# A change to a kernel

A Trainium2 kernel in raw Bass. Each change is traced through the code before it is run; then its result is given, and at the end why.

## The inputs

From the reference program:

~~~python
kernel_name = 'mk_adaln_d1_jaxref_r8_82b141'
~~~

The reference program's inputs, by name, type and shape:

~~~text
L0_attn_hidden_states: float32 [1, 1024, 512]
L0_attn_q_weight: float32 [512, 512]
L0_attn_q_scale: float32 [512]
L0_attn_k_weight: float32 [128, 512]
L0_attn_k_scale: float32 [128]
L0_attn_v_weight: float32 [128, 512]
L0_attn_v_scale: float32 [128]
L0_attn_o_weight: float32 [512, 512]
L0_attn_o_scale: float32 [512]
L0_ffn_gate_w: float32 [16, 512]
L0_ffn_w_gate_up: float32 [16, 256, 512]
L0_ffn_w_down: float32 [16, 512, 128]
L0_ffn_shared_w_gate_up: float32 [1024, 512]
L0_ffn_shared_w_down: float32 [512, 512]
L0_c: float32 [1, 512]
L0_wmod: float32 [512, 3072]
~~~

## The kernel

This version passes the check below. Parts that the changes do not touch are left out, as marked.

~~~python
import concourse.bass as bass
from concourse import mybir
from contextlib import ExitStack
P = 128
S = 1024
D = 512
KC = D // P
TT = S // P
HALF = 512
NH, NKV, DH = 32, 8, 16
G = NH // NKV
KV = NKV * DH
QK_TILES = (D + KV) // P
PARTS = 3
Q_PARTS_OF = (3, 2, 1)
KROWS = sum(Q_PARTS_OF) * DH
AROWS = KROWS + PARTS
E, I, TOPK = 16, 128, 2
SI = 512
TILES = (TOPK * S - E) // P + E
PARTS_OUT = 32 * QK_TILES
LN_EPS = 1e-5
MAX_BANKS = 3
HALF_UNITS = G * (TT // 2) * 2
# ... lines 25 to 30 stand in the diff
MOD_ROWS = {2: 0, 5: 1}
Y_RING = 4
def build(nc, x, wqkv, wo, qk_scale, v_scale, o_scale, gate, wgu, wd, sgu, sd, c, wmod, out):
# ... lines 34 to 37 left out
    wmod_k = wmod.rearrange("(k p) n -> p k n", p=P)
    ctx = ExitStack()
    with ctx:
        def sb(name, shape, dt=f32):
            return ctx.enter_context(nc.sbuf_tensor(name, shape, dt))
        def sem(name):
            return ctx.enter_context(nc.semaphore(name))
        q_parts_d = nc.dram_tensor("q_parts_d", [NKV, PARTS, DH, G, S], bf16).ap()
        k_parts_d = nc.dram_tensor("k_parts_d", [PARTS, KV, S], bf16).ap()
        o_d = nc.dram_tensor("o_d", [NKV, 2, G, 2 * DH, HALF], f32).ap()
        inv_d = nc.dram_tensor("inv_d", [NKV, 2, G, HALF], f32).ap()
        rows_d = nc.dram_tensor("rows_d", [TILES * P, D], f32).ap()
        moe_d = nc.dram_tensor("moe_d", [TILES * P, D], f32).ap()
        wgu_sb = sb("wgu_sb", [P, E, KC * 2 * I])
        r1 = sb("r1", [P, 12288])
        r2 = sb("r2", [P, TT * D])
        r3 = sb("r3", [P, TT * D])
        rx = sb("rx", [P, TT * D])
        sgu_sb = sb("sgu_sb", [P, KC, 2 * SI])
        r5 = sb("r5", [P, KC * D])
        tmp = sb("tmp", [P, 3, D])
        rows = sb("rows", [P, 3, D])
        c_bc = sb("c_bc", [P, KC, P])
        ident = sb("ident", [P, P])
        identb = sb("identb", [P, P], bf16)
# ... lines 63 to 75 stand in the diff
        q_ring = r1[:, 0:4096].bitcast(bf16).rearrange("p (b f h n) -> p b f h n", b=2, f=2, h=G)
        k_all = r1[:, 4096:8192].bitcast(bf16).rearrange("p (h n) -> p h n", h=NKV)
        ov = r1[:, 8192:9216].rearrange("p (b n) -> p b n", b=2)
        vg = r1[:, 9216:9728].rearrange("p (b t n) -> p b t n", b=2, t=TT)
# ... lines 80 to 82 left out
        wd_sb = r1[:, 0:8192].rearrange("p (e n) -> p e n", e=E)
        h2T = r1[:, 8192:12288].rearrange("p (k n) -> p k n", k=KC)
        h2 = r3[:].rearrange("p (t n) -> p t n", n=D)
# ... lines 86 to 98 left out
        c_si = sb("c_si", [P, KC])
        mcol = sb("mcol", [P, 4, KC])
# ... lines 101 to 125 left out
        tile_no = rt[0:1, 416:416 + TILES]
        tile_cmp = tmp[0:1, 2, 0:TILES * E].rearrange("p (j e) -> p j e", e=E)
        tile_e = mxh[0:1, :, 0:TILES]
        tile_ei = sb("tile_ei", [1, TILES], i32)
        ps = ctx.enter_context(nc.psum_tensor("ps", [P, 8, HALF], f32))
# ... lines 131 to 136 stand in the diff
        h_t, hT_ready, qkv_mm, qkv_read = sem("h_t"), sem("hT_ready"), sem("qkv_mm"), sem("qkv_read")
        parts_ready, v_ready, v_ones = sem("parts_ready"), sem("v_ready"), sem("v_ones")
        parts_out = [sem("parts_out0"), sem("parts_out1")]
        k_in = sem("k_in")
        q_in = [[sem(f"q_in{b}{h}") for h in range(2)] for b in range(2)]
        max_row_in = [sem("max_row_in0"), sem("max_row_in1")]
        k_ones, identb_ready = sem("k_ones"), sem("identb_ready")
        max_slot, max_read = sem("max_slot"), sem("max_read")
        max_cols, max_parts = sem("max_cols"), sem("max_parts")
        scores, probs_ready, pv_done = sem("scores"), sem("probs_ready"), sem("pv_done")
        o_read, vg_ready = sem("o_read"), sem("vg_ready")
        o_out = [sem("o_out0"), sem("o_out1")]
        o_in = [[sem(f"o_in{b}{h}") for h in range(2)] for b in range(2)]
        sums_in = [sem("sums_in0"), sem("sums_in1")]
        inv_out = [sem("inv_out0"), sem("inv_out1")]
        inv_ready = sem("inv_ready")
        wgu_in, sgu_in, wd_in, sd_in = sem("wgu_in"), sem("sgu_in"), sem("wd_in"), sem("sd_in")
        gate_in, x2_in, zero_ready, zero_out = sem("gate_in"), sem("x2_in"), sem("zero_ready"), sem("zero_out")
        oT_ready, o_mm, o_mm_read, z_ready = sem("oT_ready"), sem("o_mm"), sem("o_mm_read"), sem("z_ready")
        z_scaled, x_added = sem("z_scaled"), sem("x_added")
        h2_ready, h2_t, h2T_ready, logits = sem("h2_ready"), sem("h2_t"), sem("h2T_ready"), sem("logits")
        shift_ready, exp_ready, hot_ready, ranks = sem("shift_ready"), sem("exp_ready"), sem("hot_ready"), sem("ranks")
        pos_ready, rows_out, tile_ready = sem("pos_ready"), sem("rows_out"), sem("tile_ready")
        s_gu, s_silu, s_act, s_down = (sem(n) for n in ("s_gu", "s_silu", "s_act", "s_down"))
        xs_in = [sem("xs_in0"), sem("xs_in1")]
        x_tr, xT_ready, gu_mm, sg_ready = sem("x_tr"), sem("xT_ready"), sem("gu_mm"), sem("sg_ready")
        act_ready, act_tr, actT_ready = sem("act_ready"), sem("act_tr"), sem("actT_ready")
        dn_mm, y_ready = sem("dn_mm"), sem("y_ready")
        y_out = [sem("y_out0"), sem("y_out1")]
# ... lines 166 to 172 stand in the diff
                return n - (n > 2)
            return g * len(PERIOD) + (n - 1)
# ... lines 175 to 206 stand in the diff
                for n in Q_PARTS_OF:
                    sp.dma_start(q_ring[row:row + n * DH, par, half],
                                 q_parts_d[bass.ds(g, 1), 0:n, :, :, cols].rearrange("g a d h n -> (g a d) h n"))\
                        .then_inc(q_in[par][half], 16)
                    row += n * DH
            def load_max(g, par, half):
                sp.wait_ge(max_parts, g * 2 + half + 1)
                sp.dma_start(q_ring[KROWS:AROWS, par, half].rearrange("p h n -> p (h n)"), mparts[:, half, :])\
# ... lines 215 to 221 left out
            def load_o(g, par, half):
# ... lines 223 to 228 left out
                sp.dma_start(sums[:, half, :],
                             o_d[bass.ds(g, 1), half, :, DH, :].rearrange("g h (c n) -> (g h) c n", n=DH))\
                    .then_inc(sums_in[half], 16)
            def load_inv(g, par, half):
                sp.wait_ge(inv_ready, g * 2 + half + 1)
                sp.dma_start(inv_d[bass.ds(g, 1), half].rearrange("g h (c n) -> (g h c) n", n=DH), sums[:, half, :])\
                    .then_inc(inv_out[half], 16)
                sp.wait_ge(mod_mm, 6)
                sp.wait_ge(inv_out[half], g * 16 + 16)
                rows64 = slice(par * G * DH, (par + 1) * G * DH)
                sp.dma_start(inv[rows64, bass.ds(chunk_of(g, par), 1), half * HALF:(half + 1) * HALF]
# ... lines 240 to 256 stand in the diff
                    load_o(g - 1, 1 - par, 1)
                load_max(g, par, 1)
                if not first:
                    load_inv(g - 1, 1 - par, 1)
                if loads:
                    sp.wait_ge(scores, g * 32 + 16)
                    load_q(g + 2, par, 0)
# ... lines 264 to 281 left out
            sp.wait_ge(pv_done, NKV * 16)
# ... lines 283 to 288 left out
            def load_rows(j, b):
                sp.dma_start(xs[:, b, :], rows_d[bass.ds(j * P, P), :]).then_inc(xs_in[b], 16)
# ... lines 291 to 296 left out
            j = TILES - 3
# ... lines 298 to 302 left out
            sp.wait_ge(out_done, 16 * TT)
        @block.gpsimd
        def _(pool):
# ... lines 306 to 313 stand in the diff
                                    pattern=[[1, P]], channel_multiplier=-1).then_inc(consts, 1)
            nc.gpsimd.iota(rev[:], pattern=[[-1, E]], base=E, channel_multiplier=0,
# ... lines 316 to 338 stand in the diff
                pool.dma_start(wgu_sb[:, bass.ds(g * 2, 2), :], wgu[:, bass.ds(g * 2, 2), :]).then_inc(wgu_in, 16)
            def divide(g, par):
                m = g // 2 if isinstance(g, int) else (g - par) // 2
                rows64 = slice(par * G * DH, (par + 1) * G * DH)
                for half in range(2):
                    if half == 0:
                        pool.wait_ge(vg_ready, min(g + 2, NKV) if isinstance(g, int) else g + 2)
                    else:
                        pool.wait_ge(oT_ready, g * 2 + 1)
                    pool.wait_ge(o_in[par][half], g // 2 * 32 + 32 if isinstance(g, int) else (g - par) * 16 + 32)
# ... lines 349 to 357 stand in the diff
                    pool.wait_ge(oT_ready, i * 4 + (2 * par + 2))
                    group_v(i * 2 + (par + 2), par)
            divide(NKV - 2, 0)
            pool.wait_ge(oT_ready, 2 * NKV - 2)
            divide(NKV - 1, 1)
            for t in range(TT):
                pool.wait_ge(z_ready, t + 1)
                if t == 0:
                    pool.wait_ge(oT_ready, 2 * NKV)
                    pool.wait_ge(x2_in, 32)
                else:
                    pool.wait_ge(x_added, t)
                nc.gpsimd.tensor_tensor(h2[:, t, :], h2[:, t, :], rows[:, 0, :], ALU.mult).then_inc(z_scaled, 1)
# ... lines 371 to 376 stand in the diff
                    nc.gpsimd.indirect_dma_start(
                        out=rows_d, out_offset=bass.IndirectOffsetOnAxis(ap=pos[:, k, t:t + 1], axis=0),
                        in_=h2[:, t, :], in_offset=None).then_inc(rows_out, 16)
            pool.wait_ge(y_out[0], 16 * ((TILES + 1) // 2))
            pool.wait_ge(y_out[1], 16 * (TILES // 2))
            for t in range(TT):
                if t >= Y_RING:
                    pool.wait_ge(out_ready, t - Y_RING + 1)
                for k in range(TOPK):
                    nc.gpsimd.indirect_dma_start(
                        out=y_in[:, t % Y_RING, k, :], out_offset=None, in_=moe_d,
                        in_offset=bass.IndirectOffsetOnAxis(ap=pos[:, k, t:t + 1], axis=0))\
                        .then_inc(got_y[t % Y_RING], 16)
        @block.scalar
        def _(act):
            act.wait_ge(c_in, 16)
            nc.scalar.activation(c_si[:], c_sb[:], ACT.Silu).then_inc(c_ready, 1)
# ... lines 394 to 408 stand in the diff
            nc.scalar.activation(signw_o, signw_o, ACT.Sign).then_inc(sign_ready, 1)
            for n in range(2 * QK_TILES):
                act.wait_ge(qkv_mm, n + 1)
                if n == 0:
                    act.wait_ge(scales_ready, 1)
                if n >= 2:
# ... lines 415 to 423 stand in the diff
                    act.wait_ge(o_out[half], g * 16)
                nc.scalar.activation(ov[:, half, :], ps[:, 4, :], ACT.Copy).then_inc(o_read, 1)
            def group(g, first=False):
                for s in range(16):
                    for i in range(2):
# ... lines 429 to 431 left out
                        nc.scalar.activation(probs[:, (2 * s + i) % 4, :],
                                             ps[:, 2 * i:2 * i + 2, :].rearrange("p b n -> p (b n)"),
                                             ACT.Exp, scale=DH ** -0.5).then_inc(probs_ready, 1)
# ... lines 435 to 449 left out
            def modulate(half):
                for k in range(KC):
                    n = half * KC + k
                    act.wait_ge(h2_t, n + 1)
                    nc.scalar.activation(h2T[:, k, half * HALF:(half + 1) * HALF], ps[:, 4 + n % 2, :], ACT.Identity,
                                         bias=mcol[:, 2, k:k + 1], scale=mcol[:, 3, k:k + 1]).then_inc(h2T_ready, 1)
# ... lines 456 to 476 left out
            def copy_act(j, b, first=False):
# ... lines 478 to 480 left out
                nc.scalar.activation(actT[:, b, :], ps[:, b, 0:P], ACT.Copy).then_inc(actT_ready, 1)
            def copy_y(j, b, first=False):
# ... lines 483 to 485 left out
                nc.scalar.activation(y_sb[:, b, :], ps[:, 6 + b, :], ACT.Copy).then_inc(y_ready, 1)
                act.wait_ge(y_ready, j + 1)
                act.dma_start(moe_d[bass.ds(j * P, P), :], y_sb[:, b, :]).then_inc(y_out[b], 16)
# ... lines 489 to 504 left out
            for t in range(TT):
                act.wait_ge(got_y[t % Y_RING], 32 * (t // Y_RING + 1))
                y0 = y_in[:, t % Y_RING, 0, :]
                nc.scalar.activation(y0, y0, ACT.Copy, scale=wcol[:, 0, t:t + 1]).then_inc(y0_ready, 1)
        @block.vector
        def _(dve):
            linked = [0]
            def link(ins):
                linked[0] += 1
                ins.then_inc(dve_chain, 1)
                dve.wait_ge(dve_chain, linked[0])
# ... lines 516 to 521 left out
            z, za, zm = tmp[:, 0, :], tmp[:, 1, :], tmp[:, 2, :].bitcast(i32)
# ... lines 523 to 525 left out
            for h in range(2):
# ... lines 527 to 529 left out
                V.tensor_scalar(rstd[:, 4 * h:4 * h + 4], mv[:, 4 * h:4 * h + 4, 1], LN_EPS, None, ALU.add)\
                    .then_inc(var_ready, 1)
                dve.wait_ge(std_ready, h + 1)
                link(V.reciprocal(rstd[:, 4 * h:4 * h + 4], rstd[:, 4 * h:4 * h + 4]))
# ... lines 534 to 554 stand in the diff
                if n >= 2:
                    dve.wait_ge(parts_out[n % 2], 32 * (n // 2))
                st = parts_st[:, n % 2]
                link(V.tensor_copy(st[:, 0, :], v))
                link(V.tensor_tensor(v, v, st[:, 0, :], ALU.subtract))
# ... lines 560 to 569 stand in the diff
                nan_to_num(z, za, zm)
# ... lines 571 to 594 stand in the diff
                    bank = ps[:, 5 + n % MAX_BANKS, :]
                    if kind == "unit":
                        half, u = divmod(u, HALF_UNITS)
# ... lines 598 to 614 stand in the diff
                step(1, V.tensor_tensor(mxc, pairs[:, :, 0], pairs[:, :, 1], ALU.max))
                step(2, V.tensor_scalar(mcols[:, 0, :], mxc, -1.0, None, ALU.mult))
                step(3, V.scalar_tensor_tensor(out=mrest[:, 0, :], in0=mxc, scalar=-1.0, in1=mcols[:, 0, :],
                                               op0=ALU.mult, op1=ALU.subtract))
                step(4, V.tensor_copy(mcols[:, 1, :], mrest[:, 0, :]))
                V.tensor_tensor(mcols[:, 2, :], mrest[:, 0, :], mcols[:, 1, :], ALU.subtract).then_inc(max_cols, 1)
            def read_parts(g, half, before_it, bank, wait_sent):
                if wait_sent:
                    dve.wait_ge(max_row_in[half], g * 16)
                V.tensor_copy(mparts[:, half, :], bank[0:PARTS * 16, 0:P]).then_inc(max_parts, 1)
                dve.wait_ge(max_parts, g * 2 + half + 1)
                V.sem_inc(max_read, 1)
# ... lines 627 to 643 stand in the diff
                if t == TT // 2:
                    dve.wait_ge(oT_ready, 2 * NKV)
                z = h2[:, t, :]
                dve.wait_ge(o_mm, t + 1)
                V.tensor_tensor(z, ps[:, t % 3, :], rows[:, 2, :], ALU.mult).then_inc(o_mm_read, 1)
# ... lines 649 to 651 left out
                nan_to_num(z, za, zm)
                V.sem_inc(z_ready, 1)
            def variance(t):
                dve.wait_ge(x_added, t + 1)
                norm_stats(t)
                V.tensor_scalar(rstd[:, t:t + 1], mv[:, t, 1:2], LN_EPS, None, ALU.add).then_inc(var_ready, 1)
            def norm(t):
                dve.wait_ge(std_ready, 3 + t)
                link(V.reciprocal(rstd[:, t:t + 1], rstd[:, t:t + 1]))
                V.scalar_tensor_tensor(out=shift[:, t:t + 1], in0=mv[:, t, 0:1], scalar=-1.0, in1=rstd[:, t:t + 1],
                                       op0=ALU.mult, op1=ALU.mult).then_inc(norm_ready, 1)
# ... lines 663 to 669 left out
            def shared_mult(n):
                half, i = divmod(n, KC)
                dve.wait_ge(s_silu, n + 1)
                V.tensor_tensor(asT[:, i, half * HALF:(half + 1) * HALF], tmp[:, n % 2, :],
                                ps[:, 6 * (1 - n % 2) + 1, :], ALU.mult).then_inc(s_act, 1)
            shared_mult(0)
            dve.wait_ge(consts, 7)
# ... lines 677 to 682 stand in the diff
            dve.wait_ge(exp_ready, 1)
            link(V.tensor_reduce(col[:, 1, :], pr, AX, ALU.add))
            link(V.reciprocal(col[:, 1, :], col[:, 1, :]))
            link(V.tensor_tensor(pr, pr, bc(col[:, 1, :]), ALU.mult))
            link(V.memset(hot, 0.0))
            for k in range(TOPK):
                link(V.tensor_reduce(col[:, 2 + k, :], pr, AX, ALU.max))
                link(V.tensor_tensor(cand, pr, bc(col[:, 2 + k, :]), ALU.is_equal))
                link(V.tensor_tensor(cand, cand, rev[:].unsqueeze(1).to_broadcast([P, TT, E]), ALU.mult))
# ... lines 692 to 696 left out
            V.tensor_tensor(both, hot[:, 0], hot[:, 1], ALU.add).then_inc(hot_ready, 1)
# ... lines 698 to 750 left out
            for t in range(TT):
# ... lines 752 to 754 left out
                link(V.scalar_tensor_tensor(out=z, in0=y[:, 1, :], scalar=wcol[:, 1, t:t + 1], in1=ps[:, t, :],
                                            op0=ALU.mult, op1=ALU.add))
                link(V.tensor_tensor(z, z, y[:, 0, :], ALU.add))
                link(V.tensor_tensor(z, z, rows[:, 1, :], ALU.mult))
                V.tensor_tensor(x_sb[:, t, :], x_sb[:, t, :], z, ALU.add).then_inc(out_ready, 1)
                dve.wait_ge(out_ready, t + 1)
        @block.tensor
        def _(pe):
# ... lines 763 to 803 stand in the diff
                else:
                    pe.wait_ge(qkv_read, u - 1)
                o = ps[:, 2 + u % 2, :]
                if m < QK_TILES:
                    w = D if m == 0 else (m - 1) * P
                    for k in range(KC):
                        last = mm(o, signw[:, k, w:w + P], hT[:, k, half * HALF:(half + 1) * HALF], k, KC)
                else:
                    for t in range(4):
                        for k in range(KC):
# ... lines 814 to 830 stand in the diff
                    if first and (kind, u) == ("transpose", 1):
                        continue
                    if not first:
                        pe.wait_ge(max_read, slots_before(g, n) + (1 - MAX_BANKS))
                    elif n >= MAX_BANKS:
                        pe.wait_ge(max_read, slots_before(g, n - MAX_BANKS) + (n != 5))
                    bank = ps[:, 5 + n % MAX_BANKS, :]
                    if kind == "unit":
                        half, v = divmod(u, HALF_UNITS)
                        hd, t, kh = v // TT, half * (TT // 2) + (v // 2) % (TT // 2), v % 2
                        if v == 0:
                            pe.wait_ge(q_in[par][half], q_loads(g, par))
                        T.matmul(bank, q_ring[0:KROWS, par, half, hd, (t % 4) * P:(t % 4 + 1) * P],
                                 keys(g, 0, KROWS, kh * HALF, HALF), start=True, stop=True).then_inc(max_slot, 1)
                    else:
                        pe.wait_ge(max_cols, (g * 2 if u else g * 2 + 1))
                        T.matmul(bank[0:PARTS * 16, 0:P], mcols.rearrange("p a n -> p (a n)"),
                                    identb[:], start=True, stop=True).then_inc(max_slot, 1)
            def keys(g, row, rows_, col, n):
                return k_all[row:rows_, bass.ds(g, 1), col:col + n].rearrange("p a n -> p (a n)")
            def q_loads(g, par):
                per = 16 * len(Q_PARTS_OF)
# ... lines 853 to 876 left out
            def group(g, par, first=False, last=False):
# ... lines 878 to 901 left out
                        slots(1)
                slots(len(PERIOD) - done)
# ... lines 904 to 910 stand in the diff
                group(i * 2 + 2, 0)
            group(NKV - 1, 1, last=True)
            pv(NKV - 1, 1, 15)
            pe.wait_ge(sign_ready, 2)
            for t in range(TT):
                if t % 4 == 0:
                    pe.wait_ge(oT_ready, 2 * NKV - 1 + t // 4)
                if t >= 3:
                    pe.wait_ge(o_mm_read, t - 2)
                for m in range(KC):
                    last = mm(ps[:, t % 3, :], oT[:, m, t * P:(t + 1) * P], signw_o[:, m, :], m, KC)
                last.then_inc(o_mm, 1)
            pe.wait_ge(gate_in, 16)
            pe.wait_ge(sgu_in, 16)
# ... lines 925 to 985 left out
            def transpose_act(j, b, first=False):
# ... lines 987 to 989 left out
                T.transpose(ps[:, b, 0:P], act_sb[:, b, :], ident[:]).then_inc(act_tr, 1)
# ... lines 991 to 1034 left out
            pe.wait_ge(xT_ready, TILES)
            pe.wait_ge(act_ready, TILES)
            pe.wait_ge(actT_ready, TILES)
            pe.wait_ge(y_ready, TILES)
# ... lines 1039 to 1075 left out
~~~

## The check

Each version is built for the chip and then run in the instruction-level simulator with its race detector on. The run must end, and the outputs must be finite and agree with the reference within bounds. A version can fail by a data race, a semaphore race, a deadlock, NaN or inf, wrong values, a read of memory that it has not written, or a refusal by the build. The simulator fills memory that was never written with NaN and refuses most reads of bytes that still belong to an earlier tile.

## Change 1, to the kernel above

~~~diff
--- before.py
+++ after.py
@@ -25,6 +25,7 @@
 PERIOD = ([("unit", n) for n in (0, 1)] + [("transpose", 1)] + [("unit", n) for n in range(2, HALF_UNITS + 2)]
           + [("transpose", 0)] + [("unit", n) for n in range(HALF_UNITS + 2, 2 * HALF_UNITS)])
 LEAD = 46
+FIRST_UNITS = 7
 assert len(PERIOD) % MAX_BANKS == 0
 BIG = 1e6
 MOD_COLS = {0: 0, 1: 1, 3: 2, 4: 3}
@@ -63,13 +64,16 @@
         before = sb("before", [P, P])
         ones = sb("ones", [P, P])
         x_sb = rx[:].rearrange("p (t n) -> p t n", n=D)
-        wmod_ring = r1[:, 0:4096].rearrange("p (b k n) -> p b k n", b=2, k=KC)
-        signw = r1[:, 4096:7168].rearrange("p (k n) -> p k n", k=KC)
-        absw = r1[:, 7168:10240].rearrange("p (k n) -> p k n", k=KC)
+        wgu_flat = wgu_sb[:].rearrange("p e n -> p (e n)")
+        wmod_sb = wgu_flat[:, 4096:16384].rearrange("p (k n) -> p k n", k=KC)
+        signw = sgu_sb[:].rearrange("p k n -> p (k n)")[:, 0:3072].rearrange("p (k n) -> p k n", k=KC)
+        absw = r1[:, 0:3072].rearrange("p (k n) -> p k n", k=KC)
         absw_o = r1[:, 10240:12288].rearrange("p (k n) -> p k n", k=KC)
         v_sb = r1[:, 10240:12288].rearrange("p (t h n) -> p t h n", t=TT, h=NKV)
         zq = r1[:, 8704:9728].rearrange("p (b n) -> p b n", b=2)
-        parts_st = r1[:, 7168:8704].bitcast(bf16).rearrange("p (b a n) -> p b a n", b=2, a=PARTS)
+        parts_st = wgu_flat[:, 1024:2560].bitcast(bf16).rearrange("p (b a n) -> p b a n", b=2, a=PARTS)
+        mod_row = wgu_flat[0:1, 2560:3584].rearrange("p (b n) -> p b n", b=2)
+        sum_row = r1[0:1, 8704:8704 + D + KV]
         signw_o = r5[:].rearrange("p (k n) -> p k n", k=KC)
         xn = r2[:].rearrange("p (t n) -> p t n", n=D)
         hT = r3[:].rearrange("p (k n) -> p k n", k=KC)
@@ -131,6 +135,7 @@
         w_in, wo_in, small_in, c_in = (sem(n) for n in ("w_in", "wo_in", "small_in", "c_in"))
         x_in = [sem(f"x_in{n}") for n in range(TT // 2)]
         wmod_in = [sem("wmod_in0"), sem("wmod_in1")]
+        row_out, cols_mm, o_scaled = sem("row_out"), sem("cols_mm"), sem("o_scaled")
         consts, abs_ready, sign_ready, c_ready = (sem(n) for n in ("consts", "abs_ready", "sign_ready", "c_ready"))
         scales_ready, w_sums, mod_mm, mod_read = sem("scales_ready"), sem("w_sums"), sem("mod_mm"), sem("mod_read")
         var_ready, std_ready, xn_ready, norm_ready = (sem(n) for n in ("var_ready", "std_ready", "xn_ready", "norm_ready"))
@@ -166,7 +171,7 @@
         got_y = [sem(f"got_y{n}") for n in range(Y_RING)]
         y0_ready = sem("y0_ready")
         out_ready, out_done = sem("out_ready"), sem("out_done")
-        dve_chain, act_chain = sem("dve_chain"), sem("act_chain")
+        dve_chain, max_chain = sem("dve_chain"), sem("max_chain")
         block = ctx.enter_context(nc.Block())
         def slots_before(g, n):
             if isinstance(g, int) and g == 0:
@@ -175,32 +180,19 @@
         @block.sync
         def _(sp):
             sp.dma_start(c_sb[:], c).then_inc(c_in, 16)
-            for h in range(2):
+            def load_x(h):
                 for t in range(4 * h, 4 * h + 4, 2):
                     sp.dma_start(x_sb[:, t:t + 2, :], x_t[:, t:t + 2, :]).then_inc(x_in[t // 2], 16)
-                if h == 0:
-                    sp.dma_start(signw, wqkv).then_inc(w_in, 16)
-            for j in range(2):
-                sp.dma_start(wmod_ring[:, j], wmod_k[:, :, j * D:(j + 1) * D]).then_inc(wmod_in[j], 16)
+            load_x(0)
+            sp.dma_start(wmod_sb[:, :, 0:2 * D], wmod_k[:, :, 0:2 * D]).then_inc(wmod_in[0], 16)
+            sp.dma_start(signw, wqkv).then_inc(w_in, 16)
+            load_x(1)
             sp.dma_start(qk_sc[:], qk_scale).then_inc(small_in, 16)
             sp.dma_start(v_sc[:], v_scale.partition_broadcast(P)).then_inc(small_in, 16)
             sp.dma_start(rows[:, 2, :], o_scale.partition_broadcast(P)).then_inc(small_in, 16)
             sp.dma_start(signw_o, wo).then_inc(wo_in, 16)
+            sp.dma_start(wmod_sb[:, :, 2 * D:], wmod_k[:, :, 2 * D:]).then_inc(wmod_in[1], 16)
             sp.dma_start(gate_sb[:], gate).then_inc(gate_in, 16)
-            for j in range(2, 4):
-                sp.wait_ge(mod_mm, j - 1)
-                sp.dma_start(wmod_ring[:, j % 2], wmod_k[:, :, j * D:(j + 1) * D]).then_inc(wmod_in[j % 2], 16)
-            for n in range(2 * QK_TILES):
-                m, half = divmod(n, 2)
-                cols = slice(half * HALF, (half + 1) * HALF)
-                sp.wait_ge(parts_ready, n + 1)
-                for b in range(2):
-                    r = slice(b * G * DH, (b + 1) * G * DH)
-                    dst = (k_parts_d[:, r, cols].rearrange("a p n -> p a n") if m == 0 else
-                           q_parts_d[2 * (m - 1) + b, :, :, :, cols].rearrange("a d h n -> (d h) a n"))
-                    sp.dma_start(dst, parts_st[r, n % 2]).then_inc(parts_out[n % 2], 16)
-            for b in range(2):
-                sp.wait_ge(parts_out[b], PARTS_OUT)
             def load_q(g, par, half):
                 cols = slice(half * HALF, (half + 1) * HALF)
                 row = 0
@@ -240,17 +232,34 @@
                              .rearrange("p a n -> p (a n)"),
                              inv_d[bass.ds(g, 1), half].rearrange("g h n -> (g h) n").unsqueeze(1)
                              .to_broadcast([G, DH, HALF])).then_inc(o_in[par][half], 16)
-            sp.wait_ge(mod_mm, 6)
-            row = 0
-            for part, n in enumerate(Q_PARTS_OF):
-                for _ in range(n):
-                    sp.dma_start(k_all[row:row + DH], k_parts_d[part].rearrange("(h d) n -> d h n", d=DH))\
-                        .then_inc(k_in, 16)
-                    row += DH
-            for g in range(2):
-                for half in range(2):
-                    load_q(g, g, half)
+            for n in range(2 * QK_TILES):
+                m, half = divmod(n, 2)
+                cols = slice(half * HALF, (half + 1) * HALF)
+                sp.wait_ge(parts_ready, n + 1)
+                for b in range(2):
+                    r = slice(b * G * DH, (b + 1) * G * DH)
+                    dst = (k_parts_d[:, r, cols].rearrange("a p n -> p a n") if m == 0 else
+                           q_parts_d[2 * (m - 1) + b, :, :, :, cols].rearrange("a d h n -> (d h) a n"))
+                    sp.dma_start(dst, parts_st[r, n % 2]).then_inc(parts_out[n % 2], 16)
+                if n == 1:
+                    sp.wait_ge(parts_out[0], 32)
+                    sp.wait_ge(parts_out[1], 32)
+                    row = 0
+                    for part, copies in enumerate(Q_PARTS_OF):
+                        for _ in range(copies):
+                            sp.dma_start(k_all[row:row + DH], k_parts_d[part].rearrange("(h d) n -> d h n", d=DH))\
+                                .then_inc(k_in, 16)
+                            row += DH
+                if n == 3:
+                    sp.wait_ge(w_sums, 1)
+                    for b in range(2):
+                        sp.wait_ge(parts_out[b], 64)
+                        load_q(0, 0, b)
+            for b in range(2):
+                sp.wait_ge(parts_out[b], PARTS_OUT)
             load_max(0, 0, 0)
+            for half in range(2):
+                load_q(1, 1, half)
             def group(g, par, first=False, last=False, loads=True):
                 if not first:
                     store_o(g - 1, 1)
@@ -306,8 +315,9 @@
             nc.gpsimd.memset(ident[:], 0.0).then_inc(consts, 1)
             nc.gpsimd.memset(before[:], 1.0).then_inc(consts, 1)
             nc.gpsimd.memset(ones[:], 1.0).then_inc(consts, 1)
-            nc.gpsimd.memset(wgu_sb[:, 0, 0:D], 0.0).then_inc(zero_ready, 1)
             pool.wait_ge(consts, 3)
+            nc.gpsimd.memset(k_all[KROWS:AROWS, :, :], 1.0).then_inc(k_ones, 1)
+            pool.wait_ge(k_ones, 1)
             nc.gpsimd.affine_select(out=ident[:], in_=ident[:], compare_op=ALU.not_equal, fill=1.0, base=0,
                                     pattern=[[-1, P]], channel_multiplier=1).then_inc(consts, 1)
             nc.gpsimd.affine_select(out=before[:], in_=before[:], compare_op=ALU.is_gt, fill=0.0, base=0,
@@ -316,23 +326,21 @@
                            allow_small_or_imprecise_dtypes=True).then_inc(consts, 1)
             nc.gpsimd.iota(tile_no, pattern=[[1, TILES]], base=0, channel_multiplier=0,
                            allow_small_or_imprecise_dtypes=True).then_inc(consts, 1)
-            pool.wait_ge(zero_ready, 1)
-            pool.wait_ge(consts, 6)
+            pool.wait_ge(consts, 7)
             nc.gpsimd.tensor_copy(identb[:], ident[:]).then_inc(identb_ready, 1)
             pool.wait_ge(w_sums, 2)
             pool.wait_ge(identb_ready, 1)
             nc.gpsimd.memset(v_sb[:, :, :, DH:2 * DH], 1.0).then_inc(v_ones, 1)
-            pool.dma_start(rows_d.rearrange("(t p) n -> p t n", p=P),
-                           wgu_sb[:, 0:1, 0:D].to_broadcast([P, TILES, D])).then_inc(zero_out, 16)
+            pool.wait_ge(mod_mm, 6)
+            pool.wait_ge(v_ones, 1)
+            nc.gpsimd.memset(c_bc[:], 0.0).then_inc(zero_ready, 1)
+            pool.wait_ge(qkv_mm, 2 * QK_TILES + 2)
+            pool.dma_start(sgu_sb[:], sgu).then_inc(sgu_in, 16)
             for b in range(2):
                 pool.wait_ge(parts_out[b], PARTS_OUT)
-            pool.wait_ge(mod_mm, 6)
-            pool.wait_ge(v_ones, 1)
-            nc.gpsimd.memset(k_all[KROWS:AROWS, :, :], 1.0).then_inc(k_ones, 1)
-            pool.dma_start(sgu_sb[:], sgu).then_inc(sgu_in, 16)
+            pool.wait_ge(mod_read, 3)
+            pool.wait_ge(zero_ready, 1)
             pool.wait_ge(v_ready, 2)
-            pool.wait_ge(k_ones, 1)
-            pool.wait_ge(zero_out, 16)
             def group_v(g, par):
                 nc.gpsimd.tensor_copy(vg[:, par], v_sb[:, :, bass.ds(g, 1), :].rearrange("p t a n -> p t (a n)"))\
                     .then_inc(vg_ready, 1)
@@ -349,9 +357,16 @@
                     o = oT[rows64, bass.ds(m, 1), half * HALF:(half + 1) * HALF].rearrange("p a n -> p (a n)")
                     nc.gpsimd.tensor_tensor(o, o, inv[rows64, bass.ds(m, 1), half * HALF:(half + 1) * HALF]
                                             .rearrange("p a n -> p (a n)"), ALU.mult).then_inc(oT_ready, 1)
+            def zero_rows(first, count):
+                pool.dma_start(rows_d[bass.ds(first * P, count * P), :].rearrange("(t p) n -> p t n", p=P),
+                               c_bc[:].rearrange("p k n -> p (k n)").unsqueeze(1).to_broadcast([P, count, D]))\
+                    .then_inc(zero_out, 16)
             group_v(0, 0)
             group_v(1, 1)
+            per = TILES // (KC - 1)
+            zero_rows(per * (KC - 1), TILES - per * (KC - 1))
             with pool.Fori(0, KC - 1) as i:
+                zero_rows(i * per, per)
                 for par in range(2):
                     divide(i * 2 + par, par)
                     pool.wait_ge(pv_done, i * 32 + (par + 1) * 16)
@@ -371,6 +386,7 @@
                 pool.wait_ge(z_scaled, t + 1)
                 nc.gpsimd.tensor_tensor(x_sb[:, t, :], x_sb[:, t, :], h2[:, t, :], ALU.add).then_inc(x_added, 1)
             pool.wait_ge(pos_ready, 1)
+            pool.wait_ge(zero_out, 16 * KC)
             pool.wait_ge(h2_ready, TT)
             for t in range(TT):
                 for k in range(TOPK):
@@ -394,15 +410,22 @@
             act.wait_ge(c_ready, 1)
             nc.scalar.activation(c_bc[:], c_si[:].unsqueeze(2).to_broadcast([P, KC, P]), ACT.Copy)\
                 .then_inc(c_ready, 1)
+            def copy_row(dst, src):
+                nc.scalar.activation(dst, src, ACT.Copy).then_inc(row_out, 1)
             for h in range(2):
                 act.wait_ge(var_ready, h + 1)
                 nc.scalar.activation(rstd[:, 4 * h:4 * h + 4], rstd[:, 4 * h:4 * h + 4], ACT.Sqrt)\
                     .then_inc(std_ready, 1)
                 if h == 0:
+                    for j in range(2):
+                        act.wait_ge(mod_mm, j + 1)
+                        copy_row(mod_row[:, j, :], ps[0:1, 2 + j, :])
                     act.wait_ge(w_in, 16)
                     nc.scalar.activation(absw, signw, ACT.Abs).then_inc(abs_ready, 1)
                     act.wait_ge(abs_ready, 1)
                     nc.scalar.activation(signw, signw, ACT.Sign).then_inc(sign_ready, 1)
+            act.wait_ge(w_sums, 1)
+            copy_row(sum_row, ps[0:1, 4:6, :].rearrange("p b n -> p (b n)")[:, 0:D + KV])
             act.wait_ge(wo_in, 16)
             nc.scalar.activation(absw_o, signw_o, ACT.Abs).then_inc(abs_ready, 1)
             act.wait_ge(abs_ready, 2)
@@ -415,9 +438,9 @@
                     act.wait_ge(parts_ready, n - 1)
                 nc.scalar.activation(zq[:, n % 2, :], ps[:, 2 + n % 2, :], ACT.Copy,
                                      scale=scol[:, n // 2:n // 2 + 1]).then_inc(qkv_read, 1)
-            for j in range(4, 6):
-                act.wait_ge(mod_mm, j - 1)
-                act.dma_start(wmod_ring[:, j % 2], wmod_k[:, :, j * D:(j + 1) * D]).then_inc(wmod_in[j % 2], 16)
+            for j in (3, 4):
+                act.wait_ge(mod_mm, j + 1)
+                copy_row(mod_row[:, j % 2, :], ps[0:1, 1, :])
             def read_o(g, half):
                 act.wait_ge(pv_done, g * 16 + 8 * half + 8)
                 if not (isinstance(g, int) and g == 0):
@@ -534,21 +557,22 @@
                 for t in range(4 * h, 4 * h + 4):
                     V.tensor_scalar(xn[:, t, :], x_sb[:, t, :], mv[:, t, 0:1], rstd[:, t:t + 1],
                                     ALU.subtract, ALU.mult).then_inc(xn_ready, 1)
-            dve.wait_ge(w_sums, 1)
+                if h == 0:
+                    dve.wait_ge(cols_mm, 2)
+                    link(V.tensor_copy(mcol[:, 0, :], ps[:, 1, 0:KC]))
+                    link(V.tensor_scalar(mcol[:, 1, :], ps[:, 1, KC:2 * KC], 1.0, None, ALU.add))
+                for n in range(h * KC, (h + 1) * KC):
+                    k = n % KC
+                    dve.wait_ge(h_t, n + 1)
+                    V.tensor_scalar(hT[:, k, h * HALF:(h + 1) * HALF], ps[:, 6 + n % 2, :],
+                                    mcol[:, 1, k:k + 1], mcol[:, 0, k:k + 1], ALU.mult, ALU.add).then_inc(hT_ready, 1)
+            dve.wait_ge(cols_mm, 3)
             dve.wait_ge(small_in, 48)
             link(V.tensor_scalar(scol[:], ps[:, 0, 0:QK_TILES], 1.0 / D, 1e-8, ALU.mult, ALU.max))
-            link(V.tensor_scalar(za[:, 0:KV], ps[:, 1, 0:KV], 1.0 / D, 1e-8, ALU.mult, ALU.max))
+            link(V.tensor_scalar(za[:, 0:KV], ps[:, 5, KV:2 * KV], 1.0 / D, 1e-8, ALU.mult, ALU.max))
             link(V.tensor_tensor(v_sc[:], za[:, 0:KV], v_sc[:], ALU.mult))
             V.tensor_tensor(scol[:], scol[:], qk_sc[:], ALU.mult).then_inc(scales_ready, 1)
-            dve.wait_ge(mod_mm, 2)
-            for j in range(2):
-                link(V.tensor_scalar(mcol[:, j, :], ps[:, 3, KC * j:KC * j + KC], float(j), None, ALU.add))
-            for n in range(2 * KC):
-                half, k = divmod(n, KC)
-                dve.wait_ge(h_t, n + 1)
-                V.tensor_scalar(hT[:, k, half * HALF:(half + 1) * HALF], ps[:, n % 2, :],
-                                mcol[:, 1, k:k + 1], mcol[:, 0, k:k + 1], ALU.mult, ALU.add).then_inc(hT_ready, 1)
-            for n in range(2 * QK_TILES):
+            def split_unit(n):
                 v = zq[:, n % 2, :]
                 dve.wait_ge(qkv_read, n + 1)
                 nan_to_num(v, za, zm)
@@ -560,10 +584,11 @@
                 link(V.tensor_copy(st[:, 1, :], v))
                 V.tensor_tensor(st[:, 2, :], v, st[:, 1, :], ALU.subtract).then_inc(parts_ready, 1)
                 dve.wait_ge(parts_ready, n + 1)
-            dve.wait_ge(w_sums, 2)
-            for half in range(2):
+            def scale_v(half):
                 u = 2 * QK_TILES + half
                 dve.wait_ge(qkv_mm, u + 1)
+                if half == 0:
+                    dve.wait_ge(v_ones, 1)
                 link(V.tensor_tensor(z.rearrange("p (t n) -> p t n", n=KV),
                                      ps[:, 2 + u % 2, :].rearrange("p (t n) -> p t n", n=KV),
                                      v_sc[:].unsqueeze(1).to_broadcast([P, 4, KV]), ALU.mult))
@@ -571,24 +596,28 @@
                 V.tensor_copy(v_sb[:, 4 * half:4 * half + 4, :, 0:DH],
                               z.rearrange("p (t h n) -> p t h n", t=4, h=NKV)).then_inc(v_ready, 1)
                 dve.wait_ge(v_ready, half + 1)
-            dve.wait_ge(w_sums, 2)
-            link(V.tensor_scalar(za, ps[:, 4, :], 1.0 / D, 1e-8, ALU.mult, ALU.max))
-            link(V.tensor_tensor(rows[:, 2, :], za, rows[:, 2, :], ALU.mult))
-            for j in range(2, 6):
+            def scale_of_o():
+                dve.wait_ge(w_sums, 2)
+                link(V.tensor_scalar(za, ps[:, 4, :], 1.0 / D, 1e-8, ALU.mult, ALU.max))
+                V.tensor_tensor(rows[:, 2, :], za, rows[:, 2, :], ALU.mult).then_inc(o_scaled, 1)
+                dve.wait_ge(o_scaled, 1)
+            def gate_row(j, n):
                 dve.wait_ge(mod_mm, j + 1)
-                src = ps[:, 5 + j % 2, :]
-                if j in MOD_ROWS:
-                    link(V.tensor_scalar(z, src, 0.0, 2.0, ALU.is_ge, ALU.mult))
-                    link(V.scalar_tensor_tensor(out=za, in0=z, scalar=1.0, in1=src, op0=ALU.subtract, op1=ALU.mult))
-                    link(V.tensor_scalar(za, za, 0.25, None, ALU.max))
-                    ins = V.scalar_tensor_tensor(out=rows[:, MOD_ROWS[j], :], in0=z, scalar=1.0, in1=za,
-                                                 op0=ALU.subtract, op1=ALU.mult)
-                else:
-                    ins = V.tensor_scalar(mcol[:, MOD_COLS[j], :], src[:, 0:KC], float(j == 4), None, ALU.add)
-                ins.then_inc(mod_read, 1)
-                dve.wait_ge(mod_read, j - 1)
-            def period(g, first=False, divisors=(1, 0), wait_sent=True, chain=None):
-                for n, (kind, u) in enumerate(PERIOD):
+                src = ps[:, 0, :]
+                link(V.tensor_scalar(z, src, 0.0, 2.0, ALU.is_ge, ALU.mult))
+                link(V.scalar_tensor_tensor(out=za, in0=z, scalar=1.0, in1=src, op0=ALU.subtract, op1=ALU.mult))
+                link(V.tensor_scalar(za, za, 0.25, None, ALU.max))
+                V.scalar_tensor_tensor(out=rows[:, j // 3, :], in0=z, scalar=1.0, in1=za,
+                                       op0=ALU.subtract, op1=ALU.mult).then_inc(mod_read, 1)
+                dve.wait_ge(mod_read, n)
+            def mod_columns():
+                dve.wait_ge(cols_mm, 5)
+                link(V.tensor_copy(mcol[:, 2, :], ps[:, 4, 0:KC]))
+                V.tensor_scalar(mcol[:, 3, :], ps[:, 4, KC:2 * KC], 1.0, None, ALU.add).then_inc(mod_read, 1)
+                dve.wait_ge(mod_read, 2)
+            def period(g, first=False, divisors=(1, 0), wait_sent=True, start=0, stop=len(PERIOD)):
+                for n in range(start, stop):
+                    kind, u = PERIOD[n]
                     if first and (kind, u) == ("transpose", 1):
                         continue
                     dve.wait_ge(max_slot, slots_before(g, n) + 1)
@@ -598,17 +627,17 @@
                         V.reduce_max(mxh[:, half, u:u + 1], bank, AX).then_inc(max_read, 1)
                         if u == HALF_UNITS - 1:
                             dve.wait_ge(max_read, slots_before(g, n) + 1)
-                            split_max(g, half, chain)
+                            split_max(g, half)
                     else:
                         read_parts(g - 1 if u else g, u, slots_before(g, n), bank, wait_sent)
                     if n == 4 and 1 in divisors:
                         reciprocals(g - 2, 1)
                     if n == 37 and 0 in divisors:
                         reciprocals(g - 1, 0)
-            def split_max(g, half, chain):
+            def split_max(g, half):
                 def step(k, ins):
-                    ins.then_inc(dve_chain, 1)
-                    dve.wait_ge(dve_chain, g * 8 + (chain + 4 * half + k))
+                    ins.then_inc(max_chain, 1)
+                    dve.wait_ge(max_chain, g * 8 + (4 * half + k))
                 if half or not isinstance(g, int) or g > 0:
                     dve.wait_ge(max_parts, g * 2 + half)
                 pairs = mxh[:, half, :].rearrange("p (n k) -> p n k", k=2)
@@ -627,17 +656,25 @@
             def reciprocals(g, half):
                 dve.wait_ge(sums_in[half], g * 16 + 16)
                 V.reciprocal(sums[:, half, :], sums[:, half, :]).then_inc(inv_ready, 1)
-            base = linked[0]
-            period(0, first=True, divisors=(), wait_sent=False, chain=base)
-            period(1, divisors=(0,), wait_sent=False, chain=base)
+            for n in range(FIRST_UNITS):
+                split_unit(n)
+            scale_of_o()
+            rest = [lambda n=n: split_unit(n) for n in range(FIRST_UNITS, 2 * QK_TILES)]
+            rest += [lambda: scale_v(0), lambda: scale_v(1), lambda: gate_row(2, 1), mod_columns,
+                     lambda: gate_row(5, 3)]
+            for n, step in enumerate(rest):
+                period(0, first=True, divisors=(), wait_sent=False, start=LEAD * n // len(rest),
+                       stop=LEAD * (n + 1) // len(rest))
+                step()
+            period(0, first=True, divisors=(), wait_sent=False, start=LEAD)
+            period(1, divisors=(0,), wait_sent=False)
             with dve.Fori(2, NKV) as g:
-                period(g, chain=base)
+                period(g)
             dve.wait_ge(max_slot, slots_before(NKV, 0) + 1)
             read_parts(NKV - 1, 1, slots_before(NKV, 2), ps[:, 5 + 2, :], True)
             reciprocals(NKV - 2, 1)
             reciprocals(NKV - 1, 0)
             reciprocals(NKV - 1, 1)
-            linked[0] = base + 8 * NKV
             def scale_o(t):
                 if t == 0:
                     dve.wait_ge(oT_ready, 2 * NKV - 1)
@@ -677,6 +714,7 @@
             def bc(a):
                 return a.unsqueeze(2).to_broadcast([P, TT, E])
             dve.wait_ge(logits, TT)
+            dve.wait_ge(zero_out, 16 * KC)
             lps = ps[:, 3, 0:TT * E].rearrange("p (t e) -> p t e", e=E)
             link(V.tensor_reduce(col[:, 0, :], lps, AX, ALU.max))
             V.tensor_tensor(lg, lps, bc(col[:, 0, :]), ALU.subtract).then_inc(shift_ready, 1)
@@ -763,41 +801,46 @@
             T = nc.tensor
             def mm(o, lhsT, rhs, k, n):
                 return T.matmul(o, lhsT, rhs, start=(k == 0), stop=(k == n - 1))
-            pe.wait_ge(consts, 5)
+            def mod_as_row(j, o, lhsT):
+                for k in range(KC):
+                    last = mm(o, lhsT(k), wmod_sb[:, k, j * D:(j + 1) * D], k, KC)
+                last.then_inc(mod_mm, 1)
+            def column_of_c(k):
+                return c_si[:, k:k + 1]
+            def to_columns(o, row, first, count):
+                for n in range(count):
+                    last = T.transpose(o[:, n:n + 1], row[:, first + n * P:first + (n + 1) * P], ident[0:1, 0:1])
+                return last
+            pe.wait_ge(consts, 7)
+            pe.wait_ge(c_ready, 1)
+            pe.wait_ge(wmod_in[0], 16)
+            for j in range(2):
+                mod_as_row(j, ps[0:1, 2 + j, :], column_of_c)
+            for j in range(2):
+                pe.wait_ge(row_out, j + 1)
+                to_columns(ps[:, 1, KC * j:KC * (j + 1)], mod_row[:, j, :], 0, KC).then_inc(cols_mm, 1)
+            def transpose_xn(half):
+                pe.wait_ge(xn_ready, 4 * half + 4)
+                for k in range(KC):
+                    n = half * KC + k
+                    if n >= 2:
+                        pe.wait_ge(hT_ready, n - 1)
+                    for t in range(4):
+                        last = T.transpose(ps[:, 6 + n % 2, t * P:(t + 1) * P],
+                                           xn[:, 4 * half + t, k * P:(k + 1) * P], ident[:])
+                    last.then_inc(h_t, 1)
+            transpose_xn(0)
             pe.wait_ge(abs_ready, 1)
-            for m in range(QK_TILES):
-                w = D if m == 0 else (m - 1) * P
-                for k in range(KC):
-                    mm(ps[:, 0, m:m + 1], absw[:, k, w:w + P], ones[:, 0:1], k, KC)
             for k in range(KC):
-                last = mm(ps[:, 1, 0:KV], ones[:], absw[:, k, D + KV:], k, KC)
+                mm(ps[:, 4, :], ones[:], absw[:, k, 0:D], k, KC)
+            for k in range(KC):
+                last = mm(ps[:, 5, 0:2 * KV], ones[:], absw[:, k, D:], k, KC)
             last.then_inc(w_sums, 1)
-            def mod_cols(j, o):
-                for n in range(KC):
-                    for k in range(KC):
-                        last = mm(o[:, n:n + 1], wmod_ring[:, j % 2, k, n * P:(n + 1) * P], c_si[:, k:k + 1], k, KC)
-                last.then_inc(mod_mm, 1)
-            pe.wait_ge(c_ready, 2)
-            for j in range(2):
-                pe.wait_ge(wmod_in[j], 16)
-                mod_cols(j, ps[:, 3, KC * j:KC * (j + 1)])
-            pe.wait_ge(abs_ready, 2)
-            for k in range(KC):
-                last = mm(ps[:, 4, :], ones[:], absw_o[:, k, :], k, KC)
-            last.then_inc(w_sums, 1)
-            for n in range(2 * KC):
-                half, k = divmod(n, KC)
-                if k == 0:
-                    pe.wait_ge(xn_ready, 4 * half + 4)
-                if n == 0:
-                    pe.wait_ge(scales_ready, 1)
-                if n >= 2:
-                    pe.wait_ge(hT_ready, n - 1)
-                for t in range(4):
-                    last = T.transpose(ps[:, n % 2, t * P:(t + 1) * P], xn[:, 4 * half + t, k * P:(k + 1) * P], ident[:])
-                last.then_inc(h_t, 1)
-            pe.wait_ge(sign_ready, 1)
-            for u in range(2 * QK_TILES + 2):
+            transpose_xn(1)
+            pe.wait_ge(row_out, 3)
+            to_columns(ps[:, 0, 0:1], sum_row, D, 1)
+            to_columns(ps[:, 0, 1:QK_TILES], sum_row, 0, KC).then_inc(cols_mm, 1)
+            def unit(u):
                 m, half = divmod(u, 2)
                 if u < 2:
                     pe.wait_ge(hT_ready, KC * (half + 1))
@@ -814,17 +857,28 @@
                             a = half * HALF + t * P
                             last = mm(o[:, t * KV:(t + 1) * KV], hT[:, k, a:a + P], signw[:, k, D + KV:], k, KC)
                 last.then_inc(qkv_mm, 1)
-            for j in range(2, 6):
-                pe.wait_ge(wmod_in[j % 2], 16 * (j // 2 + 1))
-                if j >= 4:
-                    pe.wait_ge(mod_read, j - 3)
-                if j in MOD_COLS:
-                    mod_cols(j, ps[:, 5 + j % 2, 0:KC])
-                    continue
+            def sums_of_o():
+                pe.wait_ge(abs_ready, 2)
+                pe.wait_ge(scales_ready, 1)
                 for k in range(KC):
-                    last = mm(ps[:, 5 + j % 2, :], c_bc[:, k, :], wmod_ring[:, j % 2, k, :], k, KC)
-                last.then_inc(mod_mm, 1)
-            pe.wait_ge(mod_read, 4)
+                    last = mm(ps[:, 4, :], ones[:], absw_o[:, k, :], k, KC)
+                last.then_inc(w_sums, 1)
+            def gate_row(j):
+                pe.wait_ge(c_ready, 2)
+                pe.wait_ge(wmod_in[1], 16)
+                if j == 5:
+                    pe.wait_ge(mod_read, 1)
+                mod_as_row(j, ps[:, 0, :], lambda k: c_bc[:, k, :])
+            def mod_columns():
+                pe.wait_ge(o_scaled, 1)
+                for j in (3, 4):
+                    mod_as_row(j, ps[0:1, 1, :], column_of_c)
+                    pe.wait_ge(row_out, j + 1)
+                    to_columns(ps[:, 4, KC * (j - 3):KC * (j - 2)], mod_row[:, j % 2, :], 0, KC).then_inc(cols_mm, 1)
+            pe.wait_ge(sign_ready, 1)
+            for u in range(FIRST_UNITS + 1):
+                unit(u)
+            sums_of_o()
             def max_slots(g, par, start, count, first=False):
                 for n in range(start, min(start + count, len(PERIOD))):
                     kind, u = PERIOD[n]
@@ -904,7 +958,12 @@
             pe.wait_ge(k_ones, 1)
             pe.wait_ge(k_in, 16 * sum(Q_PARTS_OF))
             pe.wait_ge(identb_ready, 1)
-            max_slots(0, 0, 0, LEAD, first=True)
+            rest = [lambda u=u: unit(u) for u in range(FIRST_UNITS + 1, 2 * QK_TILES + 2)]
+            rest += [lambda: gate_row(2), mod_columns, lambda: gate_row(5), lambda: None]
+            for n, step in enumerate(rest):
+                max_slots(0, 0, LEAD * n // len(rest), LEAD * (n + 1) // len(rest) - LEAD * n // len(rest), first=True)
+                step()
+            pe.wait_ge(mod_read, 3)
             group(0, 0, first=True)
             with pe.Fori(0, 3) as i:
                 group(i * 2 + 1, 1)
~~~

### Trace

1. Hunks in order.
 - FIRST_UNITS = 7 is added.
 - wmod moves to `wgu_flat[:, 4096:16384]`, signw to sgu_sb, absw to r1 0:3072, parts_st to wgu_flat 1024:2560. New are mod_row (2560:3584) and sum_row (r1 8704:9344).
 - Semaphores row_out, cols_mm, o_scaled and max_chain are new; act_chain goes.
 - SP reorders its loads, puts the k loads after part n=1 and load_q(0) after n=3, and moves load_q(1) after load_max.
 - Pool moves k_ones early, zeroes c_bc, and zeroes rows_d in four DMAs.
 - ACT copies rows out of PSUM. DVE gets hT from banks 6/7 and splits period 0 into pieces. PE forms rows, transposes them, and interleaves units with max slots.

2. Shapes. wgu_sb holds 16*1024 = 16384 words; 12288 = 4*3072 fits wmod with six 512-wide blocks. parts_st needs 2*3*512 bf16 = 1536 words, which 1024:2560 gives. mod_row takes 2*512 and ends at 3584, below 4096. signw's 3072 words fit in 4096. No SBUF buffer grows.

3. Start of PE. `consts, 7`: three memsets, two affine_selects, two iotas make 7. `mod_as_row(j, ps[0:1, 2 + j, :], column_of_c)` has K=128, M=1, N=512: one bank. ACT copies give row_out 1 and 2. `to_columns` transposes [1,128] with ident[0:1,0:1] into [128,1], all on partition 0, so the operands are legal; output lands in bank 1 columns 0..7. The Trainium skill says first_mm clears bits but not data, so later single-shot columns leave earlier ones intact. DVE waits `cols_mm, 2`, then adds 1.0 to the second four, matching the old float(j).

4. Sums. Banks 4 and 5 hold column sums of absw 0:512 and 512:768. sum_row takes 640 words: q then k. Column 0 comes from offset D (the k tile), columns 1..4 from 0..512, the order of the old w. v sums are `ps[:, 5, KV:2 * KV]`, correct. Do ACT and DVE collide on bank 5? ACT's read increments row_out to 3, PE waits for it, and DVE waits `cols_mm, 3`; ordered.

5. Could PE overwrite bank 5, 6 or 7 with max slots too early? Unit 1 needs hT_ready 8, so banks 6/7 are drained. Unit 2 needs qkv_read 1, which ACT issues after scales_ready, which follows DVE's reads of banks 0 and 5. Banks 2/3 at unit 0 were freed by row_out 2. Bank 4: row_out 3 precedes sums_of_o.

6. sum_row shares r1 with zq. ACT's first zq write waits scales_ready, later than PE's transposes (cols_mm 3). Ordered.

7. mod counts. mod_mm: rows 0,1 give 1,2; gate_row(2) 3; j=3,4 give 4,5; gate_row(5) 6. DVE waits 3 and 6, ACT waits 4 and 5. row_out reaches 4 and 5, exactly PE's j+1. cols_mm ends at 5. mod_read: 1, 2, 3. Rows go to j//3 = 0 and 1, as in MOD_ROWS. Bank 0 for j=5 waits mod_read 1; bank 1 for j=4 waits row_out 4; bank 4 columns wait o_scaled. Before scores, PE waits `mod_read, 3`, which also follows scale_v on banks 2/3.

8. Is there a cycle in the interleave? Both sides have eight steps and cut slots at 0,5,11,17,23,28,34,40,46. PE steps: units 8,9,10,11, gate 2, columns, gate 5, none. DVE steps: split 7,8,9, v0, v1, gate 2, columns, gate 5.
 - First: unit 8 needs qkv_read 7, so ACT n=6 with parts_ready 5; seven splits are done. Split 7 needs unit 7, issued.
 - PE chunk 2 needs DVE through split 7; chunk 3 needs split 8, using unit 8 from PE step 0.
 - Unit 10 needs qkv_read 9, parts_ready 7: done. Unit 11 needs qkv_read 10, parts_ready 8, given by split 7 after chunk 0.
 - v0 on DVE needs unit 10 (PE step 2) and v_ones. Pool issues v_ones after w_sums 2, before its own mod_mm 6 wait.
 - Gate 5 on PE (step 6) needs mod_read 1 from DVE step 5. DVE's last step needs PE's step 6. Every DVE step's source lies at least one step earlier on PE.

9. Transposed slot 35 in chunk 34..40: it needs max_cols 1, produced at index 32. max_chain goes 1..4, 5..8 for g=0, then g*8 onward; exact with no outside increments. dve_chain may grow between chunks, since no link runs inside the Fori.

10. SP. At n=1 both parts_out are 32, with only those stores outstanding; k loads read finished DRAM. At n=3 parts_out 64 covers q tile m=1, groups 0 and 1, both halves. load_q into r1 0:2048 overwrites absw, but `w_sums, 1` is waited. load_q(1,1) covers 2048:4096, later still. DVE split 4 waits parts_out[0] 64, which SP has issued at n=2. load_max(0) waits max_parts 1, on which DVE's splits no longer depend. The DMA page's hazard, an intermediate count shared by two flights, is absent: no later store is issued on the same semaphore before its wait can pass.

11. k_ones now writes partitions 96..98 of r1 4096:8192 early. absw ends at 3072 and k copies stop at row 96; no overlap.

12. Pool. c_bc is zeroed after mod_mm 6, its last matmul. sgu overwrites signw after qkv_mm 12, all units. wgu loads follow parts_out 160, mod_read 3 (so cols_mm 5): parts_st, mod_row and wmod are all dead. vg over zq follows the full parts_out. Old waits on zero_out before wgu are unneeded, since the source is c_bc.

13. Zeroing. TILES = 15 + 16 = 31, per = 10: tile 30, then 0..9, 10..19, 20..29. Four DMAs give 64 = 16*KC. Pool's scatter waits 64. Source [P,count,512] matches KC*P = 512. DVE also waits 64 before the router writes, which would cover scratch aliasing c_bc.

14. Hidden: homes of mxh, mcols, mparts, and any use of act_chain. If a max buffer aliased hT or tmp, the interleave would race; the printed lines do not show this.

15. Weighing: no count, bank or buffer fails. The riskiest new access is q loading over absw while projections still run, closed by `sp.wait_ge(w_sums, 1)`; next is the wgu load over wmod, closed by `pool.wait_ge(mod_read, 3)`. The forecast is a pass, with doubt left on unseen aliases.

Verdict before the run: it passes the check (chance of passing: 82 in 100).

### Result

The version passed the check.

## Why change 1 passed

A near version failed with a data race:

~~~text
RaceCondition: Single-core race (core 0)
WRITE(c_bc) without proper synchronization with prior op READ(c_bc) that updates zero_out to 16, but this WRITE only waited on zero_out >= 0. The prior op is SDMA packets on SWDGE queue 0 (qPoolDynamic) engines 0,1,2,3,4,5,6,7,8,9,10,11,12,13,14,15 (#3 on engine 0).
Prior Instruction I-555 :  PL DMACopy out=[dt.float32@rows_d_set+1966080:[[512, 128], [1, 512]]] in=[dt.float32@c_bc_set:[[512, 128], [1, 512]]] queue=qPoolDynamic mode=Copy oob_is_err=True cce_op=AluOpType.bypass single_packet=False ant_dge_precooked=False  update:S[zero_out]+=16
[cut]
~~~

From that version to this one:

~~~diff
--- before.py
+++ after.py
@@ -715,4 +715,5 @@
                 return a.unsqueeze(2).to_broadcast([P, TT, E])
             dve.wait_ge(logits, TT)
+            dve.wait_ge(zero_out, 16 * KC)
             lps = ps[:, 3, 0:TT * E].rearrange("p (t e) -> p t e", e=E)
             link(V.tensor_reduce(col[:, 0, :], lps, AX, ALU.max))
~~~

`zero_rows` sends four Pool DMAs whose source is `c_bc`, zeroed after `mod_mm` 6. The buffer's bytes must stay unchanged until all four have finished, because a later stage writes `c_bc`. `TILES` is 31 and `per` is 10: one tile before the loop, then three times ten. The full count is therefore 64, or `16 * KC`.

Pool's own `pool.wait_ge(zero_out, 16 * KC)` stands before the scatter and does not guard the bytes of `c_bc`. What guards the bytes of `c_bc` is `dve.wait_ge(zero_out, 16 * KC)` after `dve.wait_ge(logits, TT)`.

The near version lacks just that line, and its message fits. I-555 reads `c_bc` and writes rows_d at offset 1966080, which is 30 * 128 * 512, so it is the single-tile `zero_rows`. The later WRITE to `c_bc` had "only waited on zero_out >= 0". The message does not print the writer. It is likely a Vector router instruction, since the added line stands there, but the view of `c_bc` that it uses is in left-out lines.

The deciding rule comes from the message: a write over a DMA's source needs proper synchronization with that DMA's read, here through a wait on `zero_out`. The Trainium skill's page on DMA agrees that data movement is complete only at the full increment. No chip run is shown.

The trace in hindsight. The forecast was right. Step 13 decided the point that the near run tests: it counted 1 + 3 * 10 tiles and 64, and tied the Vector wait to "scratch aliasing c_bc". That alias was a guess on left-out lines; the message confirms a later write to `c_bc`. Step 15 ranked the absw and wmod overwrites above it and left it out.

Step 8 is false at "PE chunk 2 needs DVE through split 7; chunk 3 needs split 8". Slot 14 reuses the bank of slot 11, read after split 8, and slot 20 that of slot 17, read after split 9. Their sources, units 8 and 9, are PE steps 0 and 1, so no cycle forms.

Step 14's doubt about unseen max-buffer homes is settled for the simulator.

To carry over. When a dead buffer is reused as the source of background DMAs, look for its next writer on every engine, views under other names included, and check that this write is ordered after the full count of all those DMAs, by a wait on its own engine or through a later signal of an engine that has waited; a wait on the issuing engine ahead of the destination's next use does not by itself cover the source.
